# A change to a kernel

A Trainium2 kernel in raw Bass. Each change is traced through the code before it is run; then its result is given, and at the end why.

## The inputs

From the reference program:

~~~python
kernel_name = 'mk_flamingo_gated_d4_seqx_r8_bd17b5'
~~~

The reference program's inputs, by name, type and shape:

~~~text
x: float32 [32, 128, 128]
ctx_1024: float32 [32, 77, 128]
mask_BxSxS2_if1: int32 [32, 128, 77]
g_xattn: float32 [4]
g_ffn: float32 [4]
L0_xattn_W: float32 [128, 256]
L0_xattn_b: float32 [128]
L0_ffn_w_gate: float32 [384, 128]
L0_ffn_w_up: float32 [384, 128]
L0_ffn_w_down: float32 [128, 384]
L1_xattn_in_proj_weight: float32 [384, 128]
L1_xattn_in_proj_bias: float32 [384]
L1_xattn_out_w: float32 [128, 128]
L1_xattn_out_b: float32 [128]
L1_ffn_Wp: float32 [128, 128]
L1_ffn_sim_matrix: float32 [8, 128]
L1_ffn_temperature: float32 []
L1_ffn_W1: float32 [8, 128, 512]
L1_ffn_b1: float32 [8, 512]
L1_ffn_W2: float32 [8, 512, 128]
L1_ffn_b2: float32 [8, 128]
L2_xattn_Wq: float32 [128, 128]
L2_xattn_Wkv: float32 [128, 256]
L2_xattn_Wproj: float32 [128, 128]
L2_xattn_q_gamma: float32 [8]
L2_xattn_k_gamma: float32 [8]
L2_ffn_W1: float32 [128, 512]
L2_ffn_b1: float32 [512]
L2_ffn_quantum_phases: float32 [512]
L2_ffn_quantum_weights_real: float32 [512]
L2_ffn_quantum_weights_imag: float32 [512]
L2_ffn_W2: float32 [512, 128]
L2_ffn_b2: float32 [128]
L3_xattn_Wq: float32 [128, 128]
L3_xattn_Wk: float32 [128, 128]
L3_xattn_Wv: float32 [128, 128]
L3_xattn_Wo: float32 [128, 128]
L3_xattn_bo: float32 [128]
L3_ffn_gate_w: float32 [16, 128]
L3_ffn_Wg: float32 [16, 512, 128]
L3_ffn_Wu: float32 [16, 512, 128]
L3_ffn_Wd: float32 [16, 128, 512]
L3_ffn_Sg: float32 [256, 128]
L3_ffn_Su: float32 [256, 128]
L3_ffn_Sd: float32 [128, 256]
~~~

## The kernel

This version passes the check below. Parts that the changes do not touch are left out, as marked.

~~~python
from contextlib import ExitStack
import concourse.bass as bass
from concourse import mybir
F32 = mybir.dt.float32
BF16 = mybir.dt.bfloat16
I32 = mybir.dt.int32
I16 = mybir.dt.int16
ALU = mybir.AluOpType
ACT = mybir.ActivationFunctionType
X = mybir.AxisListType.X
RMAX = bass.bass_isa.ReduceOp.max
P = 128
D = 128
NT = 32
# ... lines 15 to 20 left out
BLK = 512
# ... lines 22 to 30 left out
class Sems:
    def __init__(self, nc, ctx, stage):
        self.nc, self.stage, self.made = nc, stage, []
        ctx.callback(self.clear)
    def one(self, name):
        self.made.append(self.nc.alloc_semaphore(f"{self.stage}_{name}"))
        return self.made[-1]
# ... lines 38 to 53 left out
        loads, gates = s.one("loads"), s.one("gates")
# ... lines 55 to 99 left out
class Norm:
    CHUNKS = (4, 4, 8, 8, 8)
    def __init__(self, nc, ctx, t, stage, s, dst, who, bank=0, ring=True, banks=2, chunks=CHUNKS, like=None, ready=False, rows=None):
# ... lines 103 to 105 left out
        self.stat, self.var_ready, self.rooted, self.recip, self.scaled = (
            s.one("stat"), s.one("var_ready"), s.one("rooted"), s.one("recip"), s.one("scaled"))
        self.normed = {e: s.one(f"normed_{e}") for e in sorted(set(who))}
        self.turned, self.kept = s.one("turned"), s.one("kept")
# ... lines 110 to 115 left out
        else:
            self.st = ctx.enter_context(nc.sbuf_tensor(stage + "_st", [P, NT, 6], F32))
# ... lines 118 to 127 left out
    def tiles(self, v, first, last):
        for n in range(first, last):
            v.bn_stats(self.st[:, n, :], self.t["x"][:, n * P:(n + 1) * P]).then_inc(self.stat, 1)
        for n in range(first, last):
            v.wait_ge(self.stat, n + 1)
            v.bn_aggr(self.mv[:, n, :], self.st[:, n, :]).then_inc(self.var_ready, 1)
    def root(self, sc, c):
        at = self.at[c]
        if not self.ready:
            sc.wait_ge(self.var_ready, at.stop)
        sc.activation(self.rstd[:, at], self.mv[:, at, 1], ACT.Sqrt, bias=self.t["eps_ln"][:]).then_inc(self.rooted, 1)
    def scales(self, v, c):
        at = self.at[c]
        v.wait_ge(self.rooted, c + 1)
        v.reciprocal(self.rstd[:, at], self.rstd[:, at]).then_inc(self.recip, 1)
        v.wait_ge(self.recip, c + 1)
# ... lines 144 to 146 left out
        v.scalar_tensor_tensor(self.shift[:, at], self.mv[:, at, 0], -1.0, self.rstd[:, at], ALU.mult, ALU.mult).then_inc(self.scaled, 1)
    def centre(self, eng, e, b):
        eng.wait_ge(self.scaled, self.chunk_of(b) + 1)
        if self.ring and b >= 2:
            eng.wait_ge(self.turned, b - 1)
# ... lines 152 to 159 left out
        ins.then_inc(self.normed[e], 1)
    def turn(self, pe, b):
        for sem in self.normed.values():
            pe.wait_ge(sem, b + 1)
        if b >= self.banks:
            pe.wait_ge(self.kept, b - self.banks + 1)
        for i in range(TB):
            ins = pe.transpose(self.t["ps"][:, self.bank + b % self.banks, i * P:(i + 1) * P], self.dst(b * TB + i), self.t["ident"][:])
        ins.then_inc(self.turned, 1)
    def keep(self, sc, b):
        sc.wait_ge(self.turned, b + 1)
        sc.activation(self.t["xnT"][:, b * BLK:(b + 1) * BLK], self.t["ps"][:, self.bank + b % self.banks, :], ACT.Copy).then_inc(self.kept, 1)
def two_blocks(a):
    return lambda n: a[n // TB % 2][:, n % TB * P:(n % TB + 1) * P]
def concat_linear(nc, t, d):
    WB = 32
    NW = 9 * P // WB
    with ExitStack() as ctx:
        s = Sems(nc, ctx, "l0x")
        norm = Norm(nc, ctx, t, "l0x", s, two_blocks(t["stage"]), ("pool", "pool", "pool", "act"))
        loads, summed, mean_ready, mixed, mixed_kept, linear, residual = (
            s.one("loads"), s.one("summed"), s.one("mean_ready"), s.one("mixed"), s.one("mixed_kept"), s.one("linear"), s.one("residual"))
# ... lines 182 to 240 left out
        def _(pe):
# ... lines 242 to 246 left out
            def linears(b):
                pe.wait_ge(norm.kept, b + 1)
# ... lines 249 to 281 left out
def norm_project(nc, t, d, layer, bias_qk=False, row_any=None):
    CH = 8
    NCH = NT // CH
    with ExitStack() as ctx:
        s = Sems(nc, ctx, layer + "np")
        stat, var_ready, rooted, recip, ranked, scaled, normed = (
            s.one("stat"), s.one("var_ready"), s.one("rooted"), s.one("recip"), s.one("ranked"),
            s.one("scaled"), s.one("normed"))
        turned, kept, q_made, q_kept = s.one("turned"), s.one("kept"), s.one("q_made"), s.one("q_kept")
        ps, w = t["ps"], t["wstat"]
        st = ctx.enter_context(nc.sbuf_tensor(layer + "_np_st", [P, NT, 6], F32))
# ... lines 293 to 295 left out
        xn = [ctx.enter_context(nc.sbuf_tensor(f"{layer}_np_xn{p}", [P, BLK], F32)) for p in range(2)]
        block = ctx.enter_context(nc.Block())
        @block.vector
        def _(v):
            def stats(c):
                for n in range(c * CH, (c + 1) * CH):
                    v.bn_stats(st[:, n, :], t["x"][:, n * P:(n + 1) * P]).then_inc(stat, 1)
                for n in range(c * CH, (c + 1) * CH):
                    v.wait_ge(stat, n + 1)
                    v.bn_aggr(mv[:, n, :], st[:, n, :]).then_inc(var_ready, 1)
            def scales(c):
                at = slice(c * CH, (c + 1) * CH)
                v.wait_ge(rooted, c + 1)
                v.reciprocal(rstd[:, at], rstd[:, at]).then_inc(recip, 1)
                v.wait_ge(recip, c + 1)
# ... lines 311 to 313 left out
                v.scalar_tensor_tensor(shift[:, at], mv[:, at, 0], -1.0, rstd[:, at], ALU.mult, ALU.mult).then_inc(scaled, 1)
# ... lines 315 to 320 left out
        def _(pool):
            for b in range(NBLK):
                pool.wait_ge(scaled, b * TB // CH + 1)
                if b >= 2:
                    pool.wait_ge(turned, b - 1)
# ... lines 326 to 329 left out
                ins.then_inc(normed, 1)
        @block.tensor
        def _(pe):
            def turn(b):
                pe.wait_ge(normed, b + 1)
                if b >= 2:
                    pe.wait_ge(kept, b - 1)
                for i in range(TB):
                    ins = pe.transpose(ps[:, b % 2, i * P:(i + 1) * P], xn[b % 2][:, i * P:(i + 1) * P], t["ident"][:])
                ins.then_inc(turned, 1)
            def query(b):
                pe.wait_ge(kept, b + 1)
                if b >= 2:
                    pe.wait_ge(q_kept, b - 1)
                pe.matmul(ps[:, 2 + b % 2, :], w[:, 0:128], t["xnT"][:, b * BLK:(b + 1) * BLK], start=True, stop=True).then_inc(q_made, 1)
# ... lines 345 to 350 left out
        def _(sc):
            bias = lambda i: dict(bias=t["cols"][:, i:i + 1]) if bias_qk else {}
            fn = ACT.Identity if bias_qk else ACT.Copy
            def root(c):
                at = slice(c * CH, (c + 1) * CH)
                sc.wait_ge(var_ready, (c + 1) * CH)
                sc.activation(rstd[:, at], mv[:, at, 1], ACT.Sqrt, bias=t["eps_ln"][:]).then_inc(rooted, 1)
            def turn(b):
                sc.wait_ge(turned, b + 1)
                sc.activation(t["xnT"][:, b * BLK:(b + 1) * BLK], ps[:, b % 2, :], ACT.Copy).then_inc(kept, 1)
            def query(b):
                sc.wait_ge(q_made, b + 1)
                sc.activation(t["xnT"][:, b * BLK:(b + 1) * BLK], ps[:, 2 + b % 2, :], fn, **bias(0)).then_inc(q_kept, 1)
# ... lines 364 to 371 left out
def attention(nc, t, d, layer, gate_at, bias_v=False, bias_out=False, masked=False):
    AHEAD = 3
    GK = HG * KEYS
    with ExitStack() as ctx:
        s = Sems(nc, ctx, layer)
        loads, gb_ready, biased = s.one("loads"), s.one("gb_ready"), s.one("biased")
        kblk_ready, scored, maxed, shifted, exped, summed, recip, normed = (
            s.one("kblk_ready"), s.one("scored"), s.one("maxed"), s.one("shifted"), s.one("exped"), s.one("summed"),
            s.one("recip"), s.one("normed"))
        turned, turned_kept, vpad_ready, heads_made, heads_kept, out_made, residual = (
            s.one("turned"), s.one("turned_kept"), s.one("vpad_ready"), s.one("heads_made"), s.one("heads_kept"),
            s.one("out_made"), s.one("residual"))
        stat, var_ready, st = s.one("stat"), s.one("var_ready"), ctx.enter_context(nc.sbuf_tensor(layer + "_st", [P, 2, 6], F32))
        ps, w = t["ps"], t["wstat"]
        scale = float(HD) ** -0.5
        def sbs(name, shape, n):
            return [ctx.enter_context(nc.sbuf_tensor(f"{layer}_{name}{p}", shape, F32)) for p in range(n)]
# ... lines 389 to 402 left out
        def _(sp):
            if bias_out:
                sp.dma_start(bo[:], d[f"{layer}_bo"].partition_broadcast(P)).then_inc(loads, 16)
        @block.gpsimd
        def _(pool):
# ... lines 408 to 418 left out
            def divide(n):
                pool.wait_ge(recip, n + 1)
                pool.tensor_tensor(prob[n % 4][:], prob[n % 4][:], rden[n % 2][:].unsqueeze(2).broadcast_to([P, HEADS, KEYS]), ALU.mult).then_inc(normed, 1)
# ... lines 422 to 440 left out
        def _(pe):
# ... lines 442 to 454 left out
            def turn(n, r):
                if r == 0:
                    pe.wait_ge(normed, n + 1)
# ... lines 458 to 461 left out
                ins.then_inc(turned, 1)
# ... lines 463 to 495 left out
        def _(sc):
# ... lines 497 to 500 left out
            def keep_turned(n):
                if n >= 2:
                    sc.wait_ge(heads_made, n - 1)
                for r in range(HG):
                    sc.wait_ge(turned, 4 * n + r + 1)
                    sc.activation(pt[n % 2][:, r, :, :].rearrange("k h q -> k (h q)"), ps[0:KEYS, 6 + r % 2, :], ACT.Copy).then_inc(turned_kept, 1)
            def keep_heads(n):
# ... lines 508 to 510 left out
                if bias_v:
                    sc.activation(oT[n % 2][:], OT, ACT.Identity, bias=t["cols"][:, 2:3]).then_inc(heads_kept, 1)
# ... lines 513 to 522 left out
        def _(v):
            def shift(n):
# ... lines 525 to 527 left out
                if n >= 4:
                    v.wait_ge(turned, 4 * (n - 3))
# ... lines 530 to 533 left out
            def total(n):
                if n >= 2:
                    v.wait_ge(normed, n - 1)
# ... lines 537 to 540 left out
                v.reciprocal(rden[n % 2][:], rowsum[n % 2][:]).then_inc(recip, 1)
# ... lines 542 to 547 left out
            def spread(n):
                v.wait_ge(residual, n + 1)
                if n >= 2:
                    v.wait_ge(var_ready, n - 1)
                v.bn_stats(st[:, n % 2, :], t["x"][:, n * P:(n + 1) * P]).then_inc(stat, 1)
            def joined(n):
                v.wait_ge(stat, n + 1)
                v.bn_aggr(t["mv"][:, n, :], st[:, n % 2, :]).then_inc(var_ready, 1)
# ... lines 556 to 573 left out
def quantised_ffn(nc, t, d, gate_at, later):
    KB = 352
    NK = NT * KEYS // KB
    C = 3
    W = C * BLK
# ... lines 579 to 581 left out
    with ExitStack() as ctx:
# ... lines 583 to 590 left out
        after = Norm(nc, ctx, t, "l0f_after", Sems(nc, ctx, "l0f_after"), two_blocks(t["stage"]), ("pool", "pool", "pool", "act"), bank=4, chunks=(TB,) * NBLK, like=norm)
        q_made, q_kept = s.one("q_made"), s.one("q_kept")
        ps, wraw, wT = t["ps"], t["l0f_wraw"], t["l0f_wT"]
        def sb(name, shape, dt=F32):
            return ctx.enter_context(nc.sbuf_tensor("l0f_" + name, shape, dt))
        up, gate = t["l0f_up"], sb("gate", [P, NBLK * W])
        kT, vall, w_later = up[:, 0:NT * KEYS], up[0:KEYS, NT * KEYS:NT * KEYS + NT * P], t["wstat"]
        loads, kl_made, kl_kept, vl_made, vl_kept = s.one("loads"), s.one("kl_made"), s.one("kl_kept"), s.one("vl_made"), s.one("vl_kept")
# ... lines 599 to 616 left out
        def _(sp):
            sp.dma_start(w_later[:, 0:512], d[f"{later}_W"]).then_inc(loads, 16)
            sp.dma_start(t["cols"][:, 0:3], d[f"{later}_bqkv"]).then_inc(loads, 16)
        @block.vector
        def _(v):
# ... lines 622 to 681 left out
            for b in range(NBLK):
                v.wait_ge(norm.kept, b + 1)
# ... lines 684 to 743 left out
        def _(sc):
# ... lines 745 to 756 left out
            def later_values(b):
                sc.wait_ge(vl_made, b + 1)
                sc.activation(vall[:, b * BLK:(b + 1) * BLK], ps[0:KEYS, 7, :], ACT.Copy).then_inc(vl_kept, 1)
# ... lines 760 to 785 left out
            for c in range(NK):
                sc.wait_ge(kl_made, c + 1)
                sc.activation(kT[:, c * KB:(c + 1) * KB], ps[:, 6, 0:KB], ACT.Identity, bias=t["cols"][:, 1:2]).then_inc(kl_kept, 1)
# ... lines 789 to 793 left out
            def query(b):
                sc.wait_ge(q_made, b + 1)
                sc.activation(t["xnT"][:, b * BLK:(b + 1) * BLK], ps[:, 6 + b % 2, :], ACT.Identity, bias=t["cols"][:, 0:1]).then_inc(q_kept, 1)
# ... lines 797 to 812 left out
        def _(pe):
# ... lines 814 to 870 left out
            def query(b):
                pe.wait_ge(after.kept, b + 1)
# ... lines 873 to 878 left out
                pe.matmul(ps[:, 6 + b % 2, :], w_later[:, 0:128], t["xnT"][:, b * BLK:(b + 1) * BLK], start=True, stop=True).then_inc(q_made, 1)
# ... lines 880 to 890 left out
def route_scores(nc, t, d, stage, E, norm):
    with ExitStack() as ctx:
# ... lines 893 to 895 left out
        loads, steps, sq_ready, norm_ready, vec_ready, vec_turned, vec_kept, both_made, both_kept = (
            s.one("loads"), s.one("steps"), s.one("sq_ready"), s.one("norm_ready"), s.one("vec_ready"), s.one("vec_turned"),
            s.one("vec_kept"), s.one("both_made"), s.one("both_kept"))
# ... lines 899 to 926 left out
        def _(pe):
            def routes(b):
# ... lines 929 to 937 left out
                pe.wait_ge(ln.kept, b + 1)
# ... lines 939 to 1035 left out
def top_two(nc, t, E, gate_at):
    with ExitStack() as ctx:
        s = Sems(nc, ctx, "top2")
        steps, rank_ready, shifted, exp_ready = s.one("steps"), s.one("rank_ready"), s.one("shifted"), s.one("exp_ready")
        def sb(name, shape):
            return ctx.enter_context(nc.sbuf_tensor("top2_" + name, shape, F32))
        rank, work, best = (sb(n, [P, NT, E]) for n in ("rank", "work", "best"))
        one, two = t["hots"]
        v1, v2, first, p1, p2 = (sb(n, [P, NT]) for n in ("v1", "v2", "first", "p1", "p2"))
        sc_ = t["scores"][:, :, 0:E]
        wide = lambda a: a[:].unsqueeze(2).broadcast_to([P, NT, E])
        block = ctx.enter_context(nc.Block())
        @block.gpsimd
        def _(pool):
            pool.iota(rank[:], pattern=[[0, NT], [-1, E]], base=E, channel_multiplier=0, allow_small_or_imprecise_dtypes=True).then_inc(rank_ready, 1)
        @block.vector
        def _(v):
            step = Chain(v, steps)
            def pick(a, top, hot):
                step(v.tensor_reduce(top[:], a, X, ALU.max))
                step(v.tensor_tensor(work[:], a, wide(top), ALU.is_equal))
                step(v.tensor_tensor(work[:], work[:], rank[:], ALU.mult))
                step(v.tensor_reduce(first[:], work[:], X, ALU.max))
                step(v.tensor_tensor(hot[:], rank[:], wide(first), ALU.is_equal))
            v.wait_ge(rank_ready, 1)
            pick(sc_, v1, one)
            step(v.scalar_tensor_tensor(best[:], one[:], -1e30, sc_, ALU.mult, ALU.add))
            pick(best[:], v2, two)
            v.tensor_tensor(p2[:], v2[:], v1[:], ALU.subtract).then_inc(shifted, 1)
            v.wait_ge(exp_ready, 1)
            step(v.tensor_scalar(p1[:], p2[:], 1.0, None, ALU.add))
            step(v.reciprocal(p1[:], p1[:]))
            step(v.tensor_scalar(p1[:], p1[:], t["gate"][:, gate_at:gate_at + 1], None, ALU.mult))
            step(v.tensor_tensor(t["sel"][:].rearrange("p e n -> p n e"), one[:], two[:], ALU.add))
            step(v.tensor_copy(t["share"][:, 0:NT], p1[:]))
            v.tensor_tensor(t["share"][:, NT:2 * NT], p2[:], p1[:], ALU.mult)
        @block.scalar
        def _(sc):
            sc.wait_ge(shifted, 1)
            sc.activation(p2[:], p2[:], ACT.Exp).then_inc(exp_ready, 1)
def token_layer(nc, u, d, E, K, gate_at, out):
    STEPS, HIGH = 15, 8
    C = 2
    G = TB
# ... lines 1080 to 1085 left out
    W, R, AHEAD = 3, 4, 4
# ... lines 1087 to 1089 left out
    with ExitStack() as ctx:
# ... lines 1091 to 1100 left out
        loads, gate_made, up_made, gelu_ready, up_kept, h_ready, down_made, out_kept, added, x_stored, rows_stored = (
# ... lines 1102 to 1107 left out
        def sb(name, shape, dt=F32):
            return ctx.enter_context(nc.sbuf_tensor("topk_" + name, shape, dt))
        def sbs(name, shape, n, dt=F32):
            return [sb(f"{name}{p}", shape, dt) for p in range(n)]
# ... lines 1112 to 1134 left out
        zero, idle = sb("zero", [P, 1]), sb("idle", [P, 1])
# ... lines 1136 to 1147 left out
        cols = lambda b: slice(b * BLK, (b + 1) * BLK)
# ... lines 1149 to 1153 left out
        def _(sp):
            sp.dma_start(w[:], d["l3s_W"][0, :, :]).then_inc(loads, 16)
            for b in range(NBLK):
                sp.wait_ge(added, b + 1)
                sp.dma_start(out[:, cols(b)], u["x"][:, cols(b)]).then_inc(x_stored, 16)
# ... lines 1159 to 1169 left out
        def _(pool):
# ... lines 1171 to 1187 left out
            def add(b):
                pool.wait_ge(out_kept, b + 1)
                pool.tensor_tensor(u["x"][:, cols(b)], u["x"][:, cols(b)], shared[b % 2][:], ALU.add).then_inc(added, 1)
# ... lines 1191 to 1206 left out
            def load_rows(g):
                for i in range(TB):
                    pool.indirect_dma_start(out=xg[g % R][:, i, :], out_offset=None, in_=u["rows"], in_offset=spot(g, i)).then_inc(row_came[g % R], 16)
            def add_rows(g):
                for i in range(TB):
                    pool.indirect_dma_start(out=out_rows, out_offset=spot(g, i), in_=y[g % 2][:, i, :], in_offset=None, compute_op=ALU.add).then_inc(y_added, 16)
            def pause():
                pool.tensor_tensor(idle[:], zero[:], zero[:], ALU.add).then_inc(pool_step, 1)
            pool.memset(zero[:], 0.0).then_inc(pool_step, 1)
# ... lines 1216 to 1222 left out
            for g in range(E):
# ... lines 1224 to 1227 left out
                if g + R < E:
                    pool.wait_ge(taken, g + R + 1)
                pool.wait_ge(pool_step, R + g + 1)
                pause()
                add_rows(g)
                if g + R < E:
                    load_rows(g + R)
            pool.wait_ge(y_added, 16 * TB * E)
        @block.scalar
        def _(sc):
# ... lines 1238 to 1249 left out
            def keep_out(b):
                sc.wait_ge(down_made, b + 1)
                if b >= 2:
                    sc.wait_ge(added, b - 1)
# ... lines 1254 to 1293 left out
        def _(pe):
            def product(b, c, i):
                if b >= 1:
                    pe.wait_ge(up_kept if i else gelu_ready, C * (b - 1) + c + 1)
                pe.matmul(ps[:, 4 + 2 * c + i, :], w[:, (i * C + c) * P:(i * C + c + 1) * P], u["xnT"][:, cols(b)],
# ... lines 1299 to 1354 left out
            def turn_rows(g):
                pe.wait_ge(row_came[g % R], 16 * TB * (g // R + 1))
                if g >= 1:
                    pe.wait_ge(row_kept, g)
                for i in range(TB):
                    ins = pe.transpose(ps[:, 6, i * P:(i + 1) * P], xg[g % R][:, i, 0:D], ident[:])
# ... lines 1361 to 1399 left out
        def _(v):
# ... lines 1401 to 1482 left out
            def weigh(g):
# ... lines 1484 to 1486 left out
                v.scalar_tensor_tensor(y[g % 2], ps[:, 4 + g % 2, :].rearrange("p (i d) -> p i d", d=D), gate,
                                       xg[g % R][:, :, D + g:D + g + 1].broadcast_to([P, TB, D]), ALU.mult, ALU.mult).then_inc(y_ready, 1)
# ... lines 1489 to 1514 left out
def slot_lists(nc, u, stage, E, NG, two_choices):
    G = u["G"]
    GS = G * P
    RW = D if two_choices else D + E
    NHI = NG * G if two_choices else G
    CH = NT
    NC = 2 if two_choices else E
    with ExitStack() as ctx:
# ... lines 1523 to 1528 left out
        def sb(name, shape, dt=F32):
            return ctx.enter_context(nc.sbuf_tensor(f"{stage}_slots_{name}", shape, dt))
        rows, zero = u["own_rows"], sb("zero", [P, RW])
        rank = sb("rank", [P, E, NT])
        lo, hi, tile = sb("lo", [P, NC * CH]), sb("hi", [P, NC * CH]), sb("tile", [P, CH])
        iota_lo, iota_hi, iota_e, iota_g = sb("iota_lo", [P, P]), sb("iota_hi", [P, NHI]), sb("iota_e", [P, E]), sb("iota_g", [P, NG])
        token, spare_row = sb("token", [P, 1]), sb("spare_row", [P, NG * G])
# ... lines 1536 to 1540 left out
        nums = sb("nums", [P, NG * G, 2])
        slot, none = sb("slot", [P, NG * G]), sb("none", [P, NG * G])
        if two_choices:
            groups, first, ones_e = sb("groups", [P, E]), sb("first", [P, E]), sb("ones_e", [P, E])
            begun = sb("begun", [P, NG, E + 1])
            picked = sb("picked", [P, NT, E])
            eid = sb("eid", [P, NG])
# ... lines 1548 to 1550 left out
        W = E * NT
# ... lines 1552 to 1554 left out
        def _(pool):
            step = Chain(pool, iotas)
            step(pool.memset(zero[:], 0.0))
# ... lines 1558 to 1560 left out
            step(pool.iota(iota_g[:], pattern=[[1, NG]], base=0, **wide))
            step(pool.iota(tile[:], pattern=[[1, CH]], base=0, **wide))
            step(pool.iota(token[:], pattern=[[0, 1]], base=1, channel_multiplier=1, allow_small_or_imprecise_dtypes=True))
            step(pool.iota(spare_row[:], pattern=[[0, NG], [P, G]], base=NTOK + 1, channel_multiplier=1, allow_small_or_imprecise_dtypes=True))
        @block.sync
        def _(sp):
            by_tile = lambda a: a.rearrange("(n p) f -> p n f", p=P)
            sp.wait_ge(iotas, 1)
            if not two_choices:
                sp.dma_start(by_tile(u["sum_rows"]), zero[:, 0:D].unsqueeze(1).broadcast_to([P, NT + TB, D])).then_inc(stored, 16)
                sp.wait_ge(rows_ready, 1)
            sp.dma_start(by_tile(u["rows"][NTOK:NTOK + BLK, :]), zero[:].unsqueeze(1).broadcast_to([P, TB, RW])).then_inc(stored, 16)
            sp.dma_start(by_tile(u["rows"][0:NTOK, :]), rows[:]).then_inc(stored, 16)
            sp.wait_ge(stored, 32 if two_choices else 48)
# ... lines 1575 to 1602 left out
        def _(v):
# ... lines 1604 to 1606 left out
            if two_choices:
# ... lines 1608 to 1615 left out
            if two_choices:
# ... lines 1617 to 1620 left out
                v.tensor_copy(u["dest"][:], lo[:])
# ... lines 1622 to 1639 left out
            step(v.tensor_tensor(begun[:, :, 0:E], iota_g[:].unsqueeze(2).broadcast_to([P, NG, E]),
                                 first[:].unsqueeze(1).broadcast_to([P, NG, E]), ALU.is_ge))
            step(v.tensor_tensor(u["of_expert"][:], begun[:, :, 0:E], begun[:, :, 1:E + 1], ALU.subtract))
            step(v.tensor_tensor(begun[:, :, 0:E], u["of_expert"][:], iota_e[:].unsqueeze(1).broadcast_to([P, NG, E]), ALU.mult))
            step(v.tensor_reduce(eid[:], begun[:, :, 0:E], X, ALU.add))
            step(v.tensor_copy(u["expert_of"][:], eid[:]))
            v.wait_ge(taken[1], 1)
            step(v.scalar_tensor_tensor(slot[:], nums[:, :, 1], float(P), nums[:, :, 0], ALU.mult, ALU.add))
            step(v.scalar_tensor_tensor(none[:], slot[:], 0.0, spare_row[:], ALU.is_equal, ALU.mult))
# ... lines 1649 to 1655 stand in the diff
    n_up = C * P
    width = 2 * C * P + C + D
    MT = 8
    MASK_AT = {3 + 5 * c: c for c in range(NT // MT)}
    with ExitStack() as ctx:
        s = Sems(nc, ctx, stage)
        up_came, down_came, x_came, y_stored = ([s.one(f"{n}{p}") for p in range(W)] for n in ("up_came", "down_came", "x_came", "y_stored"))
        x_turned, x_kept, made, acted, down_made, y_ready, load_step, table_in = (
            s.one("x_turned"), s.one("x_kept"), s.one("made"), s.one("acted"), s.one("down_made"), s.one("y_ready"),
            s.one("load_step"), s.one("table_in"))
        ps = u["ps"]
        def sbs(name, shape, n):
            return [ctx.enter_context(nc.sbuf_tensor(f"{stage}_g_{name}{p}", shape, F32)) for p in range(n)]
# ... lines 1669 to 1674 stand in the diff
        @block.gpsimd
        def _(pool):
            pool.memset(zero[:], 0.0).then_inc(load_step, 1)
            for g in range(NG):
                r = g % W
                if g >= W:
                    pool.wait_ge(x_turned, g - W + 1)
                pool.wait_ge(load_step, g + 1)
                pool.tensor_tensor(for_load[:], zero[:], zero[:], ALU.add).then_inc(load_step, 1)
                for i in range(G):
                    pool.indirect_dma_start(out=xg[r][:, i, :], out_offset=None, in_=u["rows"],
                                            in_offset=bass.IndirectOffsetOnAxis(ap=u["slots"][:, g * G + i:g * G + i + 1], axis=0)).then_inc(x_came[r], 16)
        @block.sync
        def _(sp):
            def load(g):
                r = g % W
                e = sp.value_load(u["expert_of"][0:1, g:g + 1], min_val=0, max_val=E - 1)
                src = d[f"{stage}_W"][bass.ds(e, 1), :, :].rearrange("e p n -> (e p) n")
# ... lines 1693 to 1698 left out
            def store(g):
                sp.wait_ge(y_ready, g + 1)
                sp.dma_start(u["y_rows"][g * GS:(g + 1) * GS, :].rearrange("(i p) f -> p i f", p=P), y[g % W][:]).then_inc(y_stored[g % W], 16)
            def load_mask(c):
                if c >= 2:
                    sp.wait_ge(m_tested[c % 2], c // 2)
# ... lines 1705 to 1710 stand in the diff
                    load_mask(MASK_AT[g + 1])
            for g in range(max(NG - W, 0), NG):
# ... lines 1713 to 1718 stand in the diff
                pe.wait_ge(x_came[g % W], 16 * G * (g // W + 1))
                if g >= 2:
                    pe.wait_ge(x_kept, g - 1)
                for i in range(G):
                    ins = pe.transpose(ps[:, 6 + g % 2, i * P:(i + 1) * P], xg[g % W][:, i, :], u["ident"][:])
# ... lines 1724 to 1742 left out
            for g in range(NG):
                up(g)
                if g + 1 < NG:
# ... lines 1746 to 1748 left out
            down(NG - 1)
        @block.scalar
        def _(sc):
# ... lines 1752 to 1765 left out
            for g in range(NG):
                for c in range(C):
                    gelu(g, c)
                if g + 1 < NG:
                    keep(g + 1)
        @block.vector
        def _(v):
# ... lines 1773 to 1782 left out
            for g in range(NG):
# ... lines 1784 to 1787 left out
                    v.wait_ge(y_stored[g % W], 16 * (g // W))
                b2 = wd[g % W][:, C * P + C:C * P + C + D]
                v.tensor_tensor(y[g % W][:], ps[:, 4 + g % 2, 0:GS].rearrange("p (i d) -> p i d", d=D),
                                b2.unsqueeze(1).broadcast_to([P, G, D]), ALU.add).then_inc(y_ready, 1)
# ... lines 1792 to 1802 stand in the diff
            s.one("q_turned"), s.one("q_kept"))
        k_made, k_squared, k_kept, k_summed, k_rooted, k_inverted, k_spread, k_normed, v_made, v_kept = (
# ... lines 1805 to 1819 stand in the diff
        tiles = lambda b: range(b * TB, (b + 1) * TB)
        at = lambda b: slice(b * TB, (b + 1) * TB)
# ... lines 1822 to 1844 stand in the diff
                pe.matmul(ps[:, 6, 0:KB], w[:, 128:256], t["ctxT"][:, c * KB:(c + 1) * KB], start=True, stop=True).then_inc(k_made, 1)
            def key_sum(c):
                pe.wait_ge(k_squared, c + 1)
                first = P - HEADS - HEADS * c
                pe.matmul(ps[:, 7, 0:KB], to_heads[:, first:first + P], ksq[c % 2][:], start=(c == 0), stop=(c == NK - 1)).then_inc(k_summed, 1)
# ... lines 1850 to 1861 left out
            def turn(b):
                pe.wait_ge(normed, b + 1)
                if b >= 2:
                    pe.wait_ge(kept, b - 1)
                for i in range(TB):
                    ins = pe.transpose(ps[:, b % 2, i * P:(i + 1) * P], xn[b % 2][:, i * P:(i + 1) * P], t["ident"][:])
                ins.then_inc(turned, 1)
            def query(b):
                pe.wait_ge(kept, b + 1)
                if b >= 2:
                    pe.wait_ge(q_normed, b - 1)
                for i, n in enumerate(tiles(b)):
                    ins = pe.matmul(ps[:, 2 + b % 2, i * P:(i + 1) * P], t["xnT"][:, cols(n)], w[:, 0:128], start=True, stop=True)
                ins.then_inc(q_made, 1)
            def turn_query(b):
# ... lines 1877 to 1879 left out
                for i in range(TB):
                    ins = pe.transpose(ps[:, 4, i * P:(i + 1) * P], qn[b % 2][:, i * P:(i + 1) * P], t["ident"][:])
# ... lines 1882 to 1908 left out
                    values(b + 1)
                query(b)
                if b < NK:
                    later_key(b)
                later_values(b)
# ... lines 1914 to 1920 stand in the diff
                    sc.wait_ge(k_summed, c - 1)
                sc.activation(ksq[c % 2][:], ps[:, 6, 0:KB], ACT.Square).then_inc(k_squared, 1)
                sc.activation(t["kT"][:, c * KB:(c + 1) * KB], ps[:, 6, 0:KB], ACT.Copy).then_inc(k_kept, 1)
            def values(b):
                sc.wait_ge(v_made, b + 1)
                sc.activation(t["vall"][:, b * BLK:(b + 1) * BLK], ps[0:KEYS, 5, :], ACT.Copy).then_inc(v_kept, 1)
            def root(b):
                sc.wait_ge(var_ready, TB * (b + 1))
                sc.activation(rstd[:, at(b)], mv[:, at(b), 1], ACT.Sqrt, bias=t["eps_ln"][:]).then_inc(rooted, 1)
            def centre(b):
                sc.wait_ge(scaled, b + 1)
                if b >= 2:
                    sc.wait_ge(turned, b - 1)
                for i, n in enumerate(tiles(b)):
                    ins = sc.activation(xn[b % 2][:, i * P:(i + 1) * P], t["x"][:, cols(n)], ACT.Identity, scale=rstd[:, n:n + 1], bias=shift[:, n:n + 1])
                ins.then_inc(normed, 1)
            def keep(b):
                sc.wait_ge(turned, b + 1)
                sc.activation(t["xnT"][:, b * BLK:(b + 1) * BLK], ps[:, b % 2, :], ACT.Copy).then_inc(kept, 1)
            def square(b):
# ... lines 1941 to 1943 left out
                sc.activation(qsq[b % 2][:], ps[:, 2 + b % 2, :], ACT.Square).then_inc(q_squared, 1)
# ... lines 1945 to 1947 left out
            def keep_query(b):
                sc.wait_ge(q_turned, b + 1)
                sc.activation(t["xnT"][:, b * BLK:(b + 1) * BLK], ps[:, 4, :], ACT.Copy, scale=gamma_q).then_inc(q_kept, 1)
# ... lines 1951 to 1953 left out
            def later_values(b):
                sc.wait_ge(vl_made, b + 1)
                sc.activation(t["vall_later"][:, b * BLK:(b + 1) * BLK], ps[0:KEYS, 7, :], ACT.Copy).then_inc(vl_kept, 1)
# ... lines 1957 to 1972 left out
                if b < NK:
                    later_key(b)
                later_values(b)
            root_query(NBLK - 1)
# ... lines 1977 to 1991 stand in the diff
                    v.wait_ge(added, n + 1)
                    v.bn_stats(st[:, n, :], t["x"][:, cols(n)]).then_inc(stat, 1)
                for n in tiles(b):
                    v.wait_ge(stat, n + 1)
                    v.bn_aggr(mv[:, n, :], st[:, n, :]).then_inc(var_ready, 1)
            def scales(b):
                v.wait_ge(rooted, b + 1)
                v.reciprocal(rstd[:, at(b)], rstd[:, at(b)]).then_inc(recip, 1)
                v.wait_ge(recip, b + 1)
                v.scalar_tensor_tensor(shift[:, at(b)], mv[:, at(b), 0], -1.0, rstd[:, at(b)], ALU.mult, ALU.mult).then_inc(scaled, 1)
            def sum_query(b):
                v.wait_ge(q_squared, b + 1)
                v.tensor_reduce(qsum[:, at(b), :], qsq[b % 2][:].rearrange("p (n h d) -> p n h d", h=HEADS, d=HD), X, ALU.add).then_inc(q_summed, 1)
            def norm_query(b):
# ... lines 2006 to 2010 left out
                v.tensor_tensor(qn[b % 2][:].rearrange("p (h d) -> p h d", d=HD), ps[:, 2 + b % 2, :].rearrange("p (h d) -> p h d", d=HD),
# ... lines 2012 to 2029 left out
def sine_ffn(nc, t, d, stage, gate_at, w_later):
    C = 4
# ... lines 2032 to 2035 left out
    with ExitStack() as ctx:
        s = Sems(nc, ctx, stage)
        norm = Norm(nc, ctx, t, stage, s, two_blocks(t["stage"]), ("pool", "pool", "pool", "pool"), bank=5, banks=1, ready=True)
        after = Norm(nc, ctx, t, stage + "_after", Sems(nc, ctx, stage + "_after"), lambda n: t["xc"][:, n * P:(n + 1) * P], ("pool", "pool", "act", "dve"),
                     ring=False, chunks=(5 * TB, TB, TB, TB), rows=t["row_any"])
        q_made, q_kept = s.one("q_made"), s.one("q_kept")
        loads, steps, phase_ready, angles, sines, amp_ready = (
            s.one("loads"), s.one("steps"), s.one("phase_ready"), s.one("angles"), s.one("sines"), s.one("amp_ready"))
# ... lines 2044 to 2047 left out
        def sbs(name, shape, n):
            return [ctx.enter_context(nc.sbuf_tensor(f"{stage}_sb_{name}{p}", shape, F32)) for p in range(n)]
        w = sbs("w", [P, 2 * C * P + C], 1)[0]
        h, ga, sn = sbs("h", [P, C, BLK], 3), sbs("ga", [P, BLK], RING), sbs("sn", [P, BLK], C)
        b2, gb = sbs("b2", [P, D], 1)[0], sbs("gb", [P, D], 1)[0]
        inp, turns, whole, sc2, tmp = (sbs(n, [P, k * C], 1)[0] for n, k in (("inp", 4), ("turns", 2), ("whole", 2), ("sc2", 2), ("tmp", 1)))
# ... lines 2054 to 2059 left out
        def _(sp):
            sp.dma_start(inp[:], d["l2f_phase"]).then_inc(loads, 16)
            sp.dma_start(w[:], d[f"{stage}_W"][0, :, :]).then_inc(loads, 16)
            sp.dma_start(b2[:], d[f"{stage}_b2"].partition_broadcast(P)).then_inc(loads, 16)
        @block.tensor
        def _(pe):
            def up(k):
                b, c = divmod(k, C)
                if c == 0:
                    pe.wait_ge(norm.kept, b + 1)
                if k >= UP:
                    pe.wait_ge(combined, k - UP + 1)
                pe.matmul(ps[:, k % UP, :], w[:, c * P:(c + 1) * P], t["xnT"][:, b * BLK:(b + 1) * BLK], start=True, stop=True).then_inc(made, 1)
# ... lines 2073 to 2093 left out
            def query(b):
                pe.wait_ge(after.kept, b + 1)
                if b >= 2:
                    pe.wait_ge(q_kept, b - 1)
                pe.matmul(ps[:, 2 + b % 2, :], w_later[:, 0:128], t["xnT"][:, b * BLK:(b + 1) * BLK], start=True, stop=True).then_inc(q_made, 1)
# ... lines 2099 to 2149 left out
        def _(pool):
            def bias(b):
                xb = t["x"][:, b * BLK:(b + 1) * BLK].rearrange("p (n d) -> p n d", d=D)
                pool.wait_ge(norm.normed["pool"], b + 1)
# ... lines 2154 to 2174 left out
        def _(v):
# ... lines 2176 to 2211 left out
            def add(b):
                v.wait_ge(down_made, b + 1)
                v.wait_ge(biased, b + 1)
                xb = t["x"][:, b * BLK:(b + 1) * BLK]
# ... lines 2216 to 2218 left out
            def keep_query(b):
                v.wait_ge(q_made, b + 1)
                v.tensor_copy(t["xnT"][:, b * BLK:(b + 1) * BLK], ps[:, 2 + b % 2, :]).then_inc(q_kept, 1)
# ... lines 2222 to 2257 left out
def build(nc, d, out, stages=range(8)):
    with ExitStack() as ctx:
# ... lines 2260 to 2265 left out
        sb("xc", [P, NT * D])
# ... lines 2267 to 2281 left out
        sb("dest", [P, 2 * NT], I32)
        sb("share", [P, 2 * NT])
# ... lines 2284 to 2289 left out
        sb("wstat", [P, 512])
        sb("cols", [P, 16])
        sb("row", [1, 2 * D])
        sb2("stage", [P, BLK])
# ... lines 2294 to 2296 left out
        def keys_and_values(own, layer):
            return (own.enter_context(nc.sbuf_tensor(layer + "_kT", [P, NT * KEYS], F32)),
                    own.enter_context(nc.sbuf_tensor(layer + "_vall", [KEYS, NT * P], F32)))
        def attention_stage(layer, gate_at, prepare, **k):
            with ExitStack() as own:
                u = dict(t)
                u["kT"], u["vall"] = keys_and_values(own, layer)
                prepare(u)
                attention(nc, u, d, layer, gate_at, **k)
        def token_choice():
            with ExitStack() as own:
                u = dict(t)
                E = 16
                def sb(name, shape, dt=F32):
                    return own.enter_context(nc.sbuf_tensor(f"l3f_route_{name}", shape, dt))
                u["own_rows"], u["scores"], u["reset"] = sb("own_rows", [P, NT, D + E]), sb("scores", [P, NT, E]), sb("reset", [P, E, NT])
                u["slots"] = sb("slots", [P, E * TB], I32)
                u["rows"] = nc.dram_tensor("l3f_rows", (NTOK, D + E), F32).ap()
                route_scores(nc, u, d, "l3f", E, False)
                token_layer(nc, u, d, E, BLK, 7, out)
        def routed(stage, E, NG, G, select, norm, experts, two_choices=False):
            with ExitStack() as own:
                u = dict(t)
                u["G"] = G
                def sb(name, shape, dt=F32):
                    return own.enter_context(nc.sbuf_tensor(f"{stage}_route_{name}", shape, dt))
                RW = D if two_choices else D + E
                u["own_rows"] = sb("own_rows", [P, NT, RW])
                u["scores"], u["sel"], u["reset"] = sb("scores", [P, NT, E]), sb("sel", [P, E, NT]), sb("reset", [P, E, NT])
                u["slots"], u["of_expert"] = sb("slots", [P, (NG + 2) * G], I32), sb("of_expert", [P, NG, E])
                u["rows"] = nc.dram_tensor(stage + "_rows", (NTOK + BLK, RW), F32).ap()
                if two_choices:
                    u["hots"] = [sb("one", [P, NT, E]), sb("two", [P, NT, E])]
                    u["expert_of"] = sb("expert_of", [P, NG], I32)
                else:
                    u["comb"] = sb("comb", [P, E, NT])
                    u["sum_rows"] = nc.dram_tensor(stage + "_sum_rows", (NTOK + BLK, D), F32).ap()
                route_scores(nc, u, d, stage, E, norm)
                select(u)
                slot_lists(nc, u, stage, E, NG, two_choices)
                experts(u)
# ... lines 2338 to 2349 left out
            if 2 in stages:
                attention(nc, u, d, "l1x", 1, bias_v=True, bias_out=True)
        with ExitStack() as held:
            t["maskall"] = held.enter_context(nc.sbuf_tensor("l3x_maskall", [P, NT * KEYS], BF16))
            if 3 in stages:
# ... lines 2355 to 2361 stand in the diff
                attention_stage("l2x", 2, lambda u: combine_project(nc, u, d, "l2x", "l3x"))
            if 5 in stages:
                sine_ffn(nc, t, d, "l2f", 6, t["w_later"])
            if 6 in stages:
                u = dict(t)
                u["kT"], u["vall"], u["wstat"] = t["kT_later"], t["vall_later"], t["w_later"]
# ... lines 2368 to 2389 left out
        E, F, _ = w.shape
        return w.reshape(E, F // P, P, D).transpose(0, 2, 1, 3).reshape(E, P, F // P * D)
    def column(b):
        E, F = b.shape
# ... lines 2394 to 2417 left out
~~~

## The check

Each version is built for the chip and then run in the instruction-level simulator with its race detector on. The run must end, and the outputs must be finite and agree with the reference within bounds. A version can fail by a data race, a semaphore race, a deadlock, NaN or inf, wrong values, a read of memory that it has not written, or a refusal by the build. The simulator fills memory that was never written with NaN and refuses most reads of bytes that still belong to an earlier tile.

## Change 1, to the kernel above

~~~diff
--- before.py
+++ after.py
@@ -1649,7 +1649,7 @@
             step(v.scalar_tensor_tensor(slot[:], slot[:], -1.0, none[:], ALU.add, ALU.add))
             step(v.tensor_copy(u["slots"][:, 0:NG * G], slot[:]))
             v.memset(u["slots"][:, NG * G:], 0)
-def chosen_experts(nc, u, d, stage, E, NG, C):
+def chosen_experts(nc, u, d, stage, E, NG, C, ahead):
     G = u["G"]
     GS = G * P
     W = 3
@@ -1669,6 +1669,7 @@
         wu, wd, xg, y = sbs("wu", [P, n_up], W), sbs("wd", [P, width - n_up], W), sbs("xg", [P, G, D], W), sbs("y", [P, G, D], W)
         xgT, h = sbs("xgT", [P, GS], 2), sbs("h", [P, C, GS], 2)
         zero, for_load, warm = (sbs(n, [P, 1], 1)[0] for n in ("zero", "for_load", "warm"))
+        ahead_came = s.one("ahead_came")
         m_came, m_tested, m_used = s.two("m_came"), s.two("m_tested"), s.two("m_used")
         nonzero = sbs("nonzero", [P, MT * KEYS], 2)
         block = ctx.enter_context(nc.Block())
@@ -1705,6 +1706,9 @@
                 sp.dma_start(u["maski"][c % 2][:], d["mask"][:, c * MT * KEYS:(c + 1) * MT * KEYS]).then_inc(m_came[c % 2], 16)
             for g in range(NG):
                 load(g)
+                if g == W:
+                    sp.dma_start(u["wstat"][:], d[f"{ahead}_W"]).then_inc(ahead_came, 16)
+                    sp.dma_start(u["cols"][:, 0:2], d[f"{ahead}_gamma"]).then_inc(ahead_came, 16)
                 if g >= W:
                     store(g - W)
                 if g + 1 in MASK_AT:
@@ -1713,6 +1717,7 @@
                 store(g)
             for r in range(W):
                 sp.wait_ge(y_stored[r], 16 * len(range(r, NG, W)))
+            sp.wait_ge(ahead_came, 32)
         @block.tensor
         def _(pe):
             def turn(g):
@@ -1792,11 +1797,11 @@
 def combine_project(nc, t, d, layer, later):
     KB = 352
     NK = NT * KEYS // KB
-    R = 8
+    R = NT // 2
     with ExitStack() as ctx:
         s = Sems(nc, ctx, layer + "c")
-        loads, halved, added, stat, var_ready, rooted, recip, scaled, normed, turned, kept = (
-            s.one("loads"), s.one("halved"), s.one("added"), s.one("stat"), s.one("var_ready"), s.one("rooted"), s.one("recip"),
+        halved, added, stat, var_ready, rooted, recip, scaled, normed, turned, kept = (
+            s.one("halved"), s.one("added"), s.one("stat"), s.one("var_ready"), s.one("rooted"), s.one("recip"),
             s.one("scaled"), s.one("normed"), s.one("turned"), s.one("kept"))
         q_made, q_squared, q_summed, q_rooted, q_inverted, q_normed, q_turned, q_kept = (
             s.one("q_made"), s.one("q_squared"), s.one("q_summed"), s.one("q_rooted"), s.one("q_inverted"), s.one("q_normed"),
@@ -1805,15 +1810,16 @@
             s.one("k_made"), s.one("k_squared"), s.one("k_kept"), s.one("k_summed"), s.one("k_rooted"), s.one("k_inverted"),
             s.one("k_spread"), s.one("k_normed"), s.one("v_made"), s.one("v_kept"))
         w_later, kl_made, kl_kept, vl_made, vl_kept = s.one("w_later"), s.one("kl_made"), s.one("kl_kept"), s.one("vl_made"), s.one("vl_kept")
-        came = [s.one(f"came{r}") for r in range(R)]
-        load_step = s.one("load_step")
+        came = s.one("came")
         ps, w = t["ps"], t["wstat"]
         def sbs(name, shape, n):
             return [ctx.enter_context(nc.sbuf_tensor(f"{layer}_c_{name}{p}", shape, F32)) for p in range(n)]
-        yg, xn, qsq, qn = sbs("yg", [P, 2, D], R), sbs("xn", [P, BLK], 2), sbs("qsq", [P, BLK], 2), sbs("qn", [P, BLK], 2)
+        more = sbs("yg", [P, R, 2, D], 1)[0]
+        in_xc = t["xc"][:].rearrange("p (n c d) -> p n c d", c=2, d=D)
+        yg = [(in_xc if n < R else more)[:, n % R, :, :] for n in range(NT)]
+        xn, qsq, qn = sbs("xn", [P, BLK], 2), sbs("qsq", [P, BLK], 2), sbs("qn", [P, BLK], 2)
         st, mv, rstd, shift = sbs("st", [P, NT, 6], 1)[0], sbs("mv", [P, NT, 2], 1)[0], sbs("rstd", [P, NT], 1)[0], sbs("shift", [P, NT], 1)[0]
         qsum, ksq, kroot = sbs("qsum", [P, NT, HEADS], 1)[0], sbs("ksq", [P, KB], 2), sbs("kroot", [P, KB], 1)[0]
-        zero, for_load = (sbs(n, [P, 1], 1)[0] for n in ("zero", "for_load"))
         to_heads, to_features = t["to_heads"], t["to_features"]
         gamma_q, gamma_k = t["cols"][:, 0:1], t["cols"][:, 1:2]
         block = ctx.enter_context(nc.Block())
@@ -1822,23 +1828,15 @@
         cols = lambda n: slice(n * P, (n + 1) * P)
         @block.sync
         def _(sp):
-            sp.dma_start(w[:, 0:512], d[f"{layer}_W"]).then_inc(loads, 16)
-            sp.dma_start(t["cols"][:, 0:2], d[f"{layer}_gamma"]).then_inc(loads, 16)
             sp.dma_start(t["w_later"][:], d[f"{later}_W"]).then_inc(w_later, 16)
         @block.gpsimd
         def _(pool):
-            pool.memset(zero[:], 0.0).then_inc(load_step, 1)
             for n in range(NT):
-                if n >= R:
-                    pool.wait_ge(added, n - R + 1)
-                pool.wait_ge(load_step, n + 1)
-                pool.tensor_tensor(for_load[:], zero[:], zero[:], ALU.add).then_inc(load_step, 1)
                 for c in range(2):
-                    pool.indirect_dma_start(out=yg[n % R][:, c, :], out_offset=None, in_=t["y_rows"],
-                                            in_offset=bass.IndirectOffsetOnAxis(ap=t["dest"][:, c * NT + n:c * NT + n + 1], axis=0)).then_inc(came[n % R], 16)
+                    pool.indirect_dma_start(out=yg[n][:, c, :], out_offset=None, in_=t["y_rows"],
+                                            in_offset=bass.IndirectOffsetOnAxis(ap=t["dest"][:, c * NT + n:c * NT + n + 1], axis=0)).then_inc(came, 16)
         @block.tensor
         def _(pe):
-            pe.wait_ge(loads, 32)
             def key(c):
                 if c >= 1:
                     pe.wait_ge(k_kept, c)
@@ -1914,7 +1912,6 @@
             turn_query(NBLK - 1)
         @block.scalar
         def _(sc):
-            sc.wait_ge(loads, 32)
             def key(c):
                 sc.wait_ge(k_made, c + 1)
                 if c >= 2:
@@ -1977,15 +1974,14 @@
             keep_query(NBLK - 1)
         @block.vector
         def _(v):
-            v.wait_ge(loads, 32)
             def add(b):
                 for n in tiles(b):
-                    v.wait_ge(came[n % R], 32 * (n // R + 1))
-                    v.scalar_tensor_tensor(t["x"][:, cols(n)], yg[n % R][:, 0, :], t["share"][:, n:n + 1], t["x"][:, cols(n)],
+                    v.wait_ge(came, 32 * (n + 1))
+                    v.scalar_tensor_tensor(t["x"][:, cols(n)], yg[n][:, 0, :], t["share"][:, n:n + 1], t["x"][:, cols(n)],
                                            ALU.mult, ALU.add).then_inc(halved, 1)
                 for n in tiles(b):
                     v.wait_ge(halved, n + 1)
-                    v.scalar_tensor_tensor(t["x"][:, cols(n)], yg[n % R][:, 1, :], t["share"][:, NT + n:NT + n + 1], t["x"][:, cols(n)],
+                    v.scalar_tensor_tensor(t["x"][:, cols(n)], yg[n][:, 1, :], t["share"][:, NT + n:NT + n + 1], t["x"][:, cols(n)],
                                            ALU.mult, ALU.add).then_inc(added, 1)
             def stats(b):
                 for n in tiles(b):
@@ -2355,7 +2351,7 @@
                 PAIR = 2
                 NG1 = (2 * NTOK + 8 * (PAIR * P - 1)) // (PAIR * P)
                 t["y_rows"] = nc.dram_tensor("l1f_y_rows", (NG1 * PAIR * P, D), F32).ap()
-                routed("l1f", 8, NG1, PAIR, lambda u: top_two(nc, u, 8, 5), True, lambda u: chosen_experts(nc, u, d, "l1f", 8, NG1, 4), two_choices=True)
+                routed("l1f", 8, NG1, PAIR, lambda u: top_two(nc, u, 8, 5), True, lambda u: chosen_experts(nc, u, d, "l1f", 8, NG1, 4, "l2x"), two_choices=True)
             t["kT_later"], t["vall_later"] = keys_and_values(held, "l3x")
             t["w_later"] = held.enter_context(nc.sbuf_tensor("l3x_w", [P, 512], F32))
             if 4 in stages:
~~~

### Trace

1. The diff, hunk by hunk.
   - `chosen_experts` gains a parameter `ahead`, and the call passes `"l2x"`.
   - It gains a semaphore `ahead_came`.
   - At `g == W`, sync issues two loads, into `u["wstat"]` and `u["cols"][:, 0:2]`, each `+16`.
   - At its end sync waits for `ahead_came` 32.
   - In `combine_project`, `R` goes from 8 to `NT // 2` = 16, and `loads` and `load_step` vanish.
   - The eight semaphores `came[r]` become one `came`.
   - `yg` becomes 32 slices, 16 in `t["xc"]` and 16 in a new tensor `more`.
   - `zero` and `for_load` go.
   - The sync block loses two loads, and the pool block loses its reuse wait, memset and pacing add.
   - Tensor, scalar and vector lose `wait_ge(loads, 32)`.
   - `add` waits `came` at `32 * (n + 1)` and reads `yg[n]`.

2. The early loads. NG1 = (8192 + 8*255)//256 = 10232//256 = 39, and W = 3, so `g == W` is met once, at g = 3. The shapes fit: `wstat` is `[P, 512]`, and the old code loaded the same `d[f"{layer}_W"]` into `w[:, 0:512]`. The gamma load keeps `cols[:, 0:2]`. Here `u = dict(t)` copies references, so `u["wstat"]` and the later `t["wstat"]` are one buffer. Can the final wait pass early? The total is 16 + 16 = 32 and the wait asks for 32, so both transfers have landed in full.

3. Does anything else use `wstat` or `cols` while these loads fly? The printed lines of `chosen_experts` use `wu`, `wd`, `xg`, `xgT`, `h`, `ps` and `ident`; none names `wstat` or `cols`. Earlier users, such as `attention(nc, u, d, "l1x", ...)`, sit in earlier blocks. Parts of the expert stage are left out, so only the printed lines speak here, and they show no conflict.

4. The removed `loads` waits. In `combine_project` the tensor engine reads `w[:, 128:256]`, and scalar reads `gamma_q` = `cols[:, 0:1]`. Both were written in the previous stage's block, whose sync program ends with `sp.wait_ge(ahead_came, 32)`. The `combine_project` block is entered only after that block closes. The vector wait guarded no byte that `add` reads. With every stage run, the producer precedes the readers.

5. The new `yg`. `xc` is `[P, NT * D]` = 4096 floats per partition. The view `"p (n c d) -> p n c d"` with c = 2 and d = 128 gives n = 16, exactly R.
   - Tile 0 maps to `in_xc[:, 0]`, tile 15 to `in_xc[:, 15]`, tile 16 to `more[:, 0]`, and tile 31 to `more[:, 15]`.
   - No two tiles share bytes, so `wait_ge(added, n - R + 1)` has no reuse left to guard.
   - The printed later writer of `xc` is the `after` norm in `sine_ffn`, a later block.

6. Space: old `yg` took 8 * 2 * 128 * 4 = 8192 bytes per partition, and `more` takes 16384. Growth is 8 KiB less the two one-column tensors. The full sum cannot be formed from the printed allocations, so no refusal can be derived.

7. Pool after the change: nothing but 64 gathers, two per tile, each `[P, D]`. Does the removed `load_step` chain carry a needed order? It ordered `zero`, `for_load` and the reuse wait, all gone. `t["dest"]` is written in the earlier `slot_lists`, and `y_rows` is completed by `sp.wait_ge(y_stored[r], 16 * len(range(r, NG, W)))`. What the gathers read is ready. A hang from too many descriptors on the Pool queue is conceivable, but no printed figure settles it.

8. The counter. Before, `came[n % R]` received the two gathers of tile n, and the next pair on that slot was held back by `added`. When `wait_ge(came[n % R], 32 * (n // R + 1))` ran, only that tile's pair could supply the last 32. Now every gather adds to one `came`, with no wait between issues.

9. First trip: vector waits 32 and reads `yg[0][:, 0, :]`. Which increments can bring `came` to 32? Gathers 0 and 1 (tile 0) bring 32 when complete, but gathers 2, 3 and on may be in flight already and add to the same count. The Trainium skill's DMA page states that a DMA raises its semaphore through up to 16 engines finishing independently, and that with two DMAs in flight on one semaphore, an early completion of the later can fill the count before the earlier has landed. It gives stale partitions as the observed outcome.

10. Could issue on one pool queue restore the order? The DMA page says descriptors start in ring order per engine and that nothing orders DMAs across the 16 engines. If one engine is a gather behind, fifteen others running ahead into tile 1 supply the missing increments. The strongly ordered increment covers only its own engine's earlier writes, so FIFO issue does not close this.

11. Middle trip, n = 15: the wait is 512, and 30 gathers are due before the pair of tile 15, which brings the sum to 512. Gathers 32 to 63 are also free to run, since nothing holds them, so 512 may be reached by a mixture. Last trip, n = 31: the wait is 1024 = 64 * 16, the full total, so only that one is exact. Thirty-one of the thirty-two waits can be met by different sets of increments.

12. The second loop of `add` waits only `halved` before reading `yg[n][:, 1, :]`, so it leans on the same `came` wait. By contrast, `x_came[g % W]` in `chosen_experts` stays one counter per slot, gated by `x_turned`. Counts themselves never fall short (1024 arrive), so vector does not hang on this.

13. Weighing. The `wstat` and `cols` prefetch closes on `ahead_came` 32, the `xc` slices are disjoint, and space stays unsettled. The fault met first is the wait on `came` at 32, which increments of unordered gathers can satisfy, with an unlanded read of `yg[0]` behind it. A semaphore race report is the forecast. What remains open is whether the detector treats gathers of one queue as completing in order, in which case the version would pass.

Verdict before the run: it fails with a semaphore race (chance of passing: 27 in 100).

### Result

The version failed with a semaphore race.

~~~text
SemaphoreRace: DVE (I-9205) waits for semaphore $133 l2xc_came >= 32, which can be met by Pool (I-8507) (incremented it to 16), Pool (I-8510) (incremented it to 32) and also by Pool (I-8615) (incremented it to 592), Pool (I-8618) (incremented it to 608): on hardware the wait may pass after either.
~~~

## Trying a fix

Step 9 found this fault. `l2xc_came >= 32` is vector's first wait in `add`; Pool I-8507 and I-8510 are tile 0's gathers, counts 16 and 32. Counts 592 and 608, gathers 37 and 38, are tile 18's pair: unordered increments on the same `came`.

~~~diff
--- before.py
+++ after.py
@@ -1811,5 +1811,5 @@
             s.one("k_spread"), s.one("k_normed"), s.one("v_made"), s.one("v_kept"))
         w_later, kl_made, kl_kept, vl_made, vl_kept = s.one("w_later"), s.one("kl_made"), s.one("kl_kept"), s.one("vl_made"), s.one("vl_kept")
-        came = s.one("came")
+        came = [s.one(f"came{b}") for b in range(NBLK)]
         ps, w = t["ps"], t["wstat"]
         def sbs(name, shape, n):
@@ -1835,5 +1835,5 @@
                 for c in range(2):
                     pool.indirect_dma_start(out=yg[n][:, c, :], out_offset=None, in_=t["y_rows"],
-                                            in_offset=bass.IndirectOffsetOnAxis(ap=t["dest"][:, c * NT + n:c * NT + n + 1], axis=0)).then_inc(came, 16)
+                                            in_offset=bass.IndirectOffsetOnAxis(ap=t["dest"][:, c * NT + n:c * NT + n + 1], axis=0)).then_inc(came[n // TB], 16)
         @block.tensor
         def _(pe):
@@ -1976,6 +1976,6 @@
         def _(v):
             def add(b):
+                v.wait_ge(came[b], 32 * TB)
                 for n in tiles(b):
-                    v.wait_ge(came, 32 * (n + 1))
                     v.scalar_tensor_tensor(t["x"][:, cols(n)], yg[n][:, 0, :], t["share"][:, n:n + 1], t["x"][:, cols(n)],
                                            ALU.mult, ALU.add).then_inc(halved, 1)
~~~

Each block of TB = 4 tiles has its own semaphore, fed by exactly 8 gathers: 128 = `32 * TB`, the full total, so no other increment can meet the wait. Pool waits on nothing, so no deadlock arises. With 32 tiles the list has 8 semaphores, as many as before the change, and SBUF use is unchanged. The remaining risk is a data race hidden behind the first report, in the gathers into `xc` or the unpaced Pool queue. Chance of passing: 86 in 100.

The patched version passed the check.

The run confirms exact totals: the patch cures the race and keeps the unpaced gathers, the 32 `yg` slices and the early loads; no chip run was made. It orders more than needed: a block's first `halved` add waits for the gathers of all its tiles, so per-tile starts are given up. The values of TB and NBLK stand on left-out lines; 4 and 8 follow from `BLK`, `P` and `NT`. No other printed place needs mending.

## Why change 1 failed

The deciding rule is in the Trainium skill's DMA page: a DMA's engines finish independently, so DMAs in flight on one semaphore can fill an earlier one's count, with stale partitions observed. A chip could therefore read stale `yg` bytes. Before the change, `came[n % R]` together with `pool.wait_ge(added, n - R + 1)` protected these lines: a slot's next pair was issued only after its last pair had been consumed.

The trace in hindsight. The forecast was right. Steps 8 to 10 decided it, and they hold. Recounted: 39 groups, 8192 and 16384 bytes, 512 at n = 15, 1024 = 64 * 16, and 31 inexact waits all hold.

The result settles step 13's doubt: the detector does not take the gathers of one queue as completing in order. The message's rival pair is tile 18's, the 37th and 38th gathers counted from one (steps 9 and 11 count from zero, where they are 36 and 37); why it names that pair and not tile 1's is not printed. Step 6's space was settled by the failing run itself, since the build had accepted the `more` buffer before the detector reported. Step 7's descriptor doubt is settled for the simulator by the patched version, which keeps the 64 unpaced gathers; a chip run is not shown. Step 3 rested partly on left-out lines, step 4 on an assumed block boundary.

To carry over. When several DMAs can be in flight on one semaphore, check for each threshold whether a DMA that it does not count can supply increments. Such an increment is safe when it is ordered after the wait, or after the increments that the wait counts. Where later DMAs have neither order, as here, only the full total is exact.
